# A change to a kernel

A Trainium2 kernel in raw Bass. Each change is traced through the code before it is run; then its result is given, and at the end why.

## The inputs

From the reference program:

~~~python
kernel_name = 'mk_recurrent_d1_jaxref_r4_60df3b'
~~~

The reference program's inputs, by name, type and shape:

~~~text
L0_attn_x: float32 [8, 512, 256]
L0_attn_w_q: float32 [256, 256]
L0_attn_w_k: float32 [256, 256]
L0_attn_w_v: float32 [256, 256]
L0_ffn_wqkv: float32 [2, 256, 1536]
L0_ffn_q_scale: float32 [2, 64]
L0_ffn_k_scale: float32 [2, 64]
L0_ffn_wo: float32 [2, 512, 256]
L0_ffn_ln_g: float32 [2, 256]
L0_ffn_ln_b: float32 [2, 256]
L0_ffn_w1: float32 [2, 256, 1364]
L0_ffn_b1: float32 [2, 1364]
L0_ffn_w2: float32 [2, 682, 256]
L0_ffn_b2: float32 [2, 256]
~~~

## The kernel

This version passes the check below. Parts that the changes do not touch are left out, as marked.

~~~python
from contextlib import ExitStack
import numpy as np
import concourse.bass as bass
from concourse import mybir
ALU = mybir.AluOpType
ACT = mybir.ActivationFunctionType
AX = mybir.AxisListType
F32 = mybir.dt.float32
F32R = mybir.dt.float32r
BF16 = mybir.dt.bfloat16
P = 128
B, N, D = 8, 512, 256
TT = N // P
KD = D // P
HEADS, DH = 8, 64
INNER = HEADS * DH
HID = int(D * 4 * 2 / 3)
HFULL = HID // P
HREM = HID - HFULL * P
HT = HFULL + 1
W1T = 2 * HFULL + 1
GATE0 = 64
LAYERS = 2
QK_SCALE = 8.0
EPS = 1e-5
XW = 2 * (N + 4)
X1 = N + 4
NLE = "natural_log_exp_and_others"
def ge(engine, sem, value):
    if not isinstance(value, int) or value > 0:
        engine.wait_ge(sem, value)
# ... lines 32 to 35 left out
def h_view(xT, b):
    return xT[:, bass.ds(b, 1), 0:2 * (X1 - 1)].rearrange("p b (k c) -> p (b k) c", k=KD)[:, :, 0:N]
# ... lines 38 to 41 left out
def start_at_zero(nc, semaphores):
    with nc.Block() as block:
        @block.sync
        def _(sp):
            for s in semaphores:
                sp.sem_clear(s)
def attention_block(nc, io, xT, ident, identb, epsc):
    ctx = ExitStack()
    with ctx:
        def sb(name, shape, dt=F32):
            return ctx.enter_context(nc.sbuf_tensor(name, shape, dt))
        def pb(name):
            return ctx.enter_context(nc.psum_tensor(name, [P, 512], F32))
        def sem(name):
            return ctx.enter_context(nc.semaphore("a_" + name))
# ... lines 57 to 61 left out
        cosT = sb("a_cos", [P, TT, D])
        sinT = sb("a_sin", [P, TT, D])
# ... lines 64 to 76 left out
        V = sb("a_v", [P, TT, D])
# ... lines 78 to 93 left out
        S = {n: sem(n) for n in names}
# ... lines 95 to 98 left out
        scale = 1.0 / np.sqrt(D)
# ... lines 100 to 106 left out
        def _(sp):
# ... lines 108 to 113 left out
            def step(i, front, back):
                if front and not (isinstance(i, int) and i == B - 1):
                    ge(sp, S["xn"], i + 1)
                    sp.dma_start(at(x_in[:, :, :].unsqueeze(1), 0), x_v[bass.ds(i + 1, 1)].rearrange("b p t d -> p b t d")).then_inc(S["x_in0"], 16)
                if back:
                    ge(sp, S["o_sb"], TT * i)
                    sp.dma_start(s_v[bass.ds(i - 1, 1)].rearrange("b p t d -> p b t d"), O[:, :, :].unsqueeze(1)).then_inc(S["out_dma"], 16)
# ... lines 121 to 127 left out
        def _(pool):
            pool.wait_ge(S["c_in"], 48)
            def step(i, front, back):
                if front:
                    for t in range(TT):
                        ge(pool, S["proj_sb"], TILES * i + t + 1)
                        ge(pool, S["rot_done"], TT * i + t - 1)
                        src = raw[:, t % 2, :].rearrange("p (q c s) -> p q c s", q=2, s=2)
                        dst = t2[:, t % 2, :].rearrange("p (q c s) -> p q c s", q=2, s=2)
                        tab = sinT[:, t, :].rearrange("p (c s) -> p c s", s=2).unsqueeze(1).broadcast_to([P, 2, D // 2, 2])
                        pool.tensor_tensor(dst[:, :, :, 0], src[:, :, :, 1], tab[:, :, :, 0], ALU.mult).then_inc(S["t2_done"], 1)
                        pool.tensor_tensor(dst[:, :, :, 1], src[:, :, :, 0], tab[:, :, :, 1], ALU.mult).then_inc(S["t2_done"], 1)
            pipeline(pool, step)
        @block.scalar
        def _(act):
# ... lines 143 to 165 left out
            def softmax(i, t):
                w = (t + 1) * P
                ge(act, S["m_bias"], TT * (i - 1) + t + 1)
                act.activation(Pr[:, t, 0:w], psS[t % 2][:, 0:w], ACT.Exp, bias=nb[:, t:t + 1], scale=scale,
                               accum_out=sums[:, t:t + 1]).then_inc(S["exp_done"], 1)
            def out(i, t):
# ... lines 172 to 175 left out
                act.activation(O[:, t, :], psO[:, 0:D], ACT.Copy, scale=rinv[:, t:t + 1]).then_inc(S["o_sb"], 1)
            def step(i, front, back):
# ... lines 178 to 201 left out
                if front:
                    for t in range(TT):
                        ge(act, S["qkT_ps"], TT * i + t + 1)
                        act.activation(QK[:, :, t * P:(t + 1) * P], psT[:, :].rearrange("p (a c) -> p a c", c=P), ACT.Copy).then_inc(S["qkT_sb"], 1)
# ... lines 206 to 209 left out
        def _(dve):
            dve.wait_ge(S["w_hi"], 1)
            dve.tensor_tensor(wlo[:, :, :], wst[:, :, :], whi[:, :, :].bitcast(F32), ALU.subtract).then_inc(S["w_lo"], 1)
# ... lines 213 to 227 left out
            def low(i):
                ge(dve, S["xT_ps"], i + 1)
                ge(dve, S["xT_hi"], KD * (i + 1))
                for k in range(KD):
                    dve.tensor_tensor(hlo[:, k, :], ring[k][:, :], hhi[:, k, :].bitcast(F32), ALU.subtract).then_inc(S["xT_lo"], 1)
# ... lines 233 to 235 left out
            def rotate(i, t):
                ge(dve, S["proj_sb"], TILES * i + t + 1)
                r = rot[:, t, :].rearrange("p (q d) -> p q d", q=2)
                tab = cosT[:, t, :].unsqueeze(1).broadcast_to([P, 2, D])
                dve.tensor_tensor(r, raw[:, t % 2, :].rearrange("p (q d) -> p q d", q=2), tab, ALU.mult).then_inc(S["t1_done"], 1)
                ge(dve, S["t1_done"], TT * i + t + 1)
                ge(dve, S["t2_done"], 2 * (TT * i + t + 1))
                dve.tensor_tensor(rot[:, t, :], rot[:, t, :], t2[:, t % 2, :], ALU.add).then_inc(S["rot_done"], 1)
            def maxima(i, t):
# ... lines 245 to 248 left out
                dve.tensor_scalar(nb[:, t:t + 1], mx[:, t:t + 1], -scale, None, ALU.mult).then_inc(S["m_bias"], 1)
# ... lines 250 to 256 left out
            def step(i, front, back):
                if front:
                    norm(i)
                if back:
                    maxima(i, 0)
                    maxima(i, 1)
                    inverse(i, 0)
                if front:
                    low(i)
                if back:
                    p_copy(i, 0)
                    inverse(i, 1)
                    maxima(i, 2)
                    p_copy(i, 1)
                if front:
                    rotate(i, 0)
                if back:
                    inverse(i, 2)
                    maxima(i, 3)
                    p_copy(i, 2)
                if front:
                    rotate(i, 1)
                if back:
                    inverse(i, 3)
                    p_copy(i, 3)
                if front:
                    rotate(i, 2)
                    rotate(i, 3)
            pipeline(dve, step)
        @block.tensor
        def _(pe):
            pe.wait_ge(S["w_in"], 48)
# ... lines 289 to 305 left out
            def project(i, t):
# ... lines 307 to 318 left out
                last.then_inc(S["proj_ps"], 1)
# ... lines 320 to 325 left out
            def scores(i, t):
# ... lines 327 to 333 left out
                last.then_inc(S["s_ps"], 1)
# ... lines 335 to 349 left out
            def step(i, front, back):
# ... lines 351 to 378 left out
                if front:
                    for t in range(TT):
                        qk_transposes(i, t)
# ... lines 382 to 396 stand in the diff
        w1_hi = sb("w1_hi", [P, KD, W1T * P], F32R)
# ... lines 398 to 412 stand in the diff
        tmp = sb("tmp", [P, 2, QKW])
        sq, t2 = tmp[:, 0, :], tmp[:, 1, :]
# ... lines 415 to 419 left out
        rn = sb("rn", [P, TT, 2 * HEADS])
        sc8 = sb("sc8", [P, TT, HEADS])
# ... lines 422 to 436 stand in the diff
        nb = sb("nb", [P, 2, TT])
        sums = sb("sums", [P, 2, TT])
# ... lines 439 to 441 left out
        psP = pb("psP", 2)
        psF = pb("psF", 2)
# ... lines 444 to 450 stand in the diff
                 "f_hi f_lo w1_ps gelu_done u_done w2_ps x_ffn").split()
        S = {n: sem(n) for n in names}
        start_at_zero(nc, S.values())
        block = ctx.enter_context(nc.Block())
# ... lines 455 to 509 stand in the diff
            def scale_k(i, t):
                n = TT * i + t + 1
                ge(pool, S["rot_done"], n)
# ... lines 513 to 534 stand in the diff
                        pr = Pr[:, h % 2, :].rearrange("p (t c) -> p t c", t=TT)
                        pool.tensor_tensor(pr[:, 0, P:2 * P], pr[:, 0, P:2 * P], rinv[:, h % 2, 0:1].broadcast_to([P, P]), ALU.mult)
                        pool.tensor_tensor(pr[:, 1:TT, :], pr[:, 1:TT, :], along(rinv[:, h % 2, 1:TT], 2 * P), ALU.mult).then_inc(S["p_done"], 1)
            pipeline(pool, step)
# ... lines 539 to 552 stand in the diff
                    ge(act, S["proj_ps"], n + 1)
                    if c == 0 and t >= 2:
                        ge(act, S["rot_done"], TT * i + t - 1)
                    dst = raw[:, t % 2, c * INNER:(c + 1) * INNER] if c < 2 else V[:, t, :]
                    act.activation(dst, ring[(t + c) % 2][:, :], ACT.Copy).then_inc(S["proj_sb"], 1)
                    if c == 1:
                        ge(act, S["proj_sb"], n + 1)
                        ge(act, S["ssq_done"], TT * i + t)
                        act.activation(sq, raw[:, t % 2, :], ACT.Square).then_inc(S["sq_done"], 1)
                ge(act, S["clamped"], TT * i + t + 1)
                act.activation(lnq[:, t, :], ssq[:, t, :], ACT.Ln).then_inc(S["lnq_done"], 1)
                ge(act, S["lnq_done"], TT * i + t + 1)
                act.activation(rn[:, t, :], lnq[:, t, :], ACT.Exp, scale=-0.5).then_inc(S["rn_done"], 1)
            def high(b, n):
                ge(act, S["proj_ps"], 3 * TT * (n - 1))
                act.activation(hhi[:, :, :], h_view(xT, b), ACT.Copy).then_inc(S["h_hi"], 1)
            def q_evac(i, t):
                ge(act, S["qT_ps"], TT * i + t + 1)
                for par in range(2):
# ... lines 572 to 588 stand in the diff
            def softmax(i, h):
# ... lines 590 to 592 left out
                for t in range(TT):
                    c0 = P if t == 0 else 0
# ... lines 595 to 614 stand in the diff
                    ge(act, S["hn_done"], i)
                    act.activation(fhi[:, :, :], dF, ACT.Copy).then_inc(S["f_hi"], 1)
                if attn:
                    q_evac(i, 1)
# ... lines 619 to 630 stand in the diff
                    for h in range(HEADS + 3):
                        if 2 <= h < HEADS + 2:
# ... lines 633 to 638 stand in the diff
                            act.activation(OT[:, pair, :], ring[pair % 2][:, :], ACT.Copy).then_inc(S["o_sb"], 1)
            high(0, 1)
# ... lines 641 to 672 stand in the diff
                ge(dve, S["ssq_done"], n + 1)
                dve.tensor_scalar(ssq[:, t, :], ssq[:, t, :], 1e-24, None, ALU.max).then_inc(S["clamped"], 1)
# ... lines 675 to 723 stand in the diff
                    dve.tensor_scalar(sc8[:, :, :], rn[:, :, 0:HEADS], QK_SCALE, None, ALU.mult)
# ... lines 725 to 735 stand in the diff
                        ps = scores_of[h % 2]
                        if h < HEADS:
                            n = HEADS * i + h + 1
                            ge(dve, S["s_ps"], n)
# ... lines 740 to 742 left out
                            dve.tensor_tensor(nb[:, h % 2, :], mx[:, h % 2, :], nsc8[:, :, h], ALU.mult).then_inc(S["m_bias"], 1)
# ... lines 744 to 746 left out
                        if h < HEADS:
# ... lines 748 to 778 stand in the diff
                    if t == 0 and c == 0:
# ... lines 780 to 783 left out
                    for k in range(KD):
                        for a, w in ((hhi, wq_hi), (hhi, wq_lo), (hlo, wq_hi)):
                            last = pe.matmul(ring[(t + c) % 2][:, :], a[:, k, t * P:(t + 1) * P], w[:, k, c * INNER:(c + 1) * INNER],
                                             start=(m == 0), stop=(m == 3 * KD - 1))
                            m += 1
                    last.then_inc(S["proj_ps"], 1)
            def mean(i):
                ge(pe, S["h_ready"], i)
                for k in range(KD):
                    last = pe.matmul(psF[:, 0:N], ones[:, :], dF[:, k], start=(k == 0), stop=(k == KD - 1))
                last.then_inc(S["mean_ps"], 1)
            def variance(i):
                ge(pe, S["sqF_done"], i)
                for k in range(KD):
                    last = pe.matmul(psF[:, N:2 * N], ones[:, :], sqF[:, k, :], start=(k == 0), stop=(k == KD - 1))
                last.then_inc(S["var_ps"], 1)
            def hidden(i, j, attn):
# ... lines 801 to 813 left out
                last.then_inc(S["w1_ps"], 1)
            def down(i, c, tiles):
# ... lines 816 to 819 left out
                if HT - 1 in tiles:
                    last.then_inc(S["w2_ps"], 1)
# ... lines 822 to 831 left out
            def scores(i, h):
# ... lines 833 to 842 left out
                last.then_inc(S["s_ps"], 1)
# ... lines 844 to 855 left out
            def values(i, h):
                pair, rows = h // 2, slice(h % 2 * DH, (h % 2 + 1) * DH)
# ... lines 858 to 863 left out
                for t in range(TT):
                    w = 2 * P if t < TT - 1 else P
                    last = pe.matmul(ring[pair % 2][rows, t * P:t * P + w], V[:, t, h * DH:(h + 1) * DH], PT[:, h % 2, t * 2 * P:t * 2 * P + w],
# ... lines 867 to 869 left out
            def output(i):
                for a in range(INNER // P):
                    ge(pe, S["o_sb"], HEADS // 2 * i + a + 1)
                    for c in range(KD):
# ... lines 874 to 888 stand in the diff
                    transposes(i, 1)
                    project(i, 3)
                    transposes(i, 2)
                if ffn:
                    hidden(i, 0, attn)
                if attn:
                    transposes(i, 3)
# ... lines 896 to 901 stand in the diff
                    ge(pe, S["x_attn"], KD * i)
                    down(i, 0, range(HT))
                if attn:
                    for h in range(1, HEADS + 3):
                        if h < HEADS:
                            scores(i, h)
                        if 2 <= h < HEADS + 2:
                            if ffn and h == HEADS:
                                ge(pe, S["exp_done"], HEADS * i + HEADS - 1)
                                down(i, 1, range(0, 2))
                            if ffn and h == HEADS + 1:
                                down(i, 1, range(2, HT))
# ... lines 914 to 923 stand in the diff
    with ctx:
        def sb(name, shape, dt=F32):
            return ctx.enter_context(nc.sbuf_tensor("c_" + name, shape, dt))
# ... lines 927 to 931 left out
        ps = [ctx.enter_context(nc.psum_tensor(f"c_ps{j}", [P, TT, D], F32)) for j in range(2)]
        names = "yT x_in0 x_in1 tr silu prod sum out0 out1".split()
        S = {n: ctx.enter_context(nc.semaphore("c_" + n)) for n in names}
# ... lines 935 to 946 left out
        def _(sp):
            def load(i, par):
                b = 2 * i + par
                ge(sp, S["sum"], b - 1)
                for dst, src in ((x_in, x_v), (s_in, s_v)):
                    sp.dma_start(at(dst, par), src[bass.ds(b, 1)].rearrange("b p t d -> p b t d")).then_inc(S[f"x_in{par}"], 16)
            pairs(sp, load)
        @block.gpsimd
        def _(pool):
            def body(i, par):
# ... lines 957 to 959 left out
                pool.tensor_tensor(E[:, par], E[:, par], s_in[:, par], ALU.mult).then_inc(S["prod"], 1)
            pairs(pool, body)
        @block.scalar
        def _(act):
            def store(i, par):
                b = 2 * i + par
                ge(act, S["sum"], b + 1)
                act.dma_start(o_v[bass.ds(b, 1)].rearrange("b p t d -> p b t d"), at(O, par)).then_inc(S[f"out{par}"], 16)
# ... lines 968 to 980 left out
            act.wait_ge(S["out0"], 16 * (B // 2))
            act.wait_ge(S["out1"], 16 * (B // 2))
        @block.vector
        def _(dve):
            def copy(i, par):
                b = 2 * i + par
                ge(dve, S["tr"], b - 1)
                dve.tensor_scalar(yT[:, par], x_view(xT, b), 1.0, None, ALU.mult).then_inc(S["yT"], 1)
            def add_x(i, par):
# ... lines 990 to 992 left out
                dve.tensor_tensor(O[:, par], E[:, par], x_in[:, par], ALU.add).then_inc(S["sum"], 1)
# ... lines 994 to 1003 left out
        def _(pe):
# ... lines 1005 to 1013 left out
def build(nc, io):
    with ExitStack() as ctx:
        xT = ctx.enter_context(nc.sbuf_tensor("xT", [P, B, XW], F32))
        ident = ctx.enter_context(nc.sbuf_tensor("ident", [P, P], F32))
        identb = ctx.enter_context(nc.sbuf_tensor("identb", [P, P], BF16))
        ones = ctx.enter_context(nc.sbuf_tensor("ones", [P, P], F32))
        epsc = ctx.enter_context(nc.sbuf_tensor("eps", [P, 1], F32))
        id_in = ctx.enter_context(nc.semaphore("id_in"))
        id_bf = ctx.enter_context(nc.semaphore("id_bf"))
        with nc.Block() as block:
            @block.sync
            def _(sp):
                sp.dma_start(ident[:, :], io["ident"]).then_inc(id_in, 16)
                sp.wait_ge(id_in, 16)
            @block.vector
            def _(dve):
                dve.memset(ones[:, :], 1.0 / D)
                dve.memset(epsc[:, :], EPS)
                dve.memset(xT[:, :, X1 - 1], 0.0)
                dve.wait_ge(id_in, 16)
# ... lines 1034 to 1041 stand in the diff
    i = np.arange(D // 2, dtype=f)
    theta = np.power(f(10000.0), f(-2.0) * (i - f(1.0)) / f(D)).astype(f)
    pos = np.arange(N, dtype=f)
    ang = pos[:, None] * theta[None, :]
    c, s = np.cos(ang).astype(f), np.sin(ang).astype(f)
    acos = np.repeat(c, 2, axis=1)
    asin = np.stack((s, -s), axis=-1).reshape(N, D)
    half = np.arange(0, DH, 2, dtype=f)
# ... lines 1050 to 1058 left out
    fcos = np.stack([c * xs, c / xs], axis=1)
    fsin = np.stack([s * xs * sign, s / xs * sign], axis=1)
    def rows(a):
# ... lines 1062 to 1068 left out
NAMES = dict(x="L0_attn_x", wq="L0_attn_w_q", wk="L0_attn_w_k", wv="L0_attn_w_v", wqkv="L0_ffn_wqkv", q_scale="L0_ffn_q_scale",
             k_scale="L0_ffn_k_scale", wo="L0_ffn_wo", ln_g="L0_ffn_ln_g", ln_b="L0_ffn_ln_b", w1="L0_ffn_w1", b1="L0_ffn_b1",
             w2="L0_ffn_w2", b2="L0_ffn_b2")
def kernel(**inputs):
# ... lines 1073 to 1076 left out
    arrays, io = {}, {}
# ... lines 1078 to 1081 left out
    for key, a in arrays.items():
        io[key[3:]] = nc.dram_tensor(key, a.shape, mybir.dt.from_np(a.dtype), kind="ExternalInput").ap()
    io["s"] = nc.dram_tensor("scratch_s", (B, N, D), F32, kind="Internal").ap()
    io["out"] = nc.dram_tensor("out_dram", (B, N, D), F32, kind="ExternalOutput").ap()
# ... lines 1086 to 1088 left out
~~~

## The check

Each version is built for the chip and then run in the instruction-level simulator with its race detector on. The run must end, and the outputs must be finite and agree with the reference within bounds. A version can fail by a data race, a semaphore race, a deadlock, NaN or inf, wrong values, a read of memory that it has not written, or a refusal by the build. The simulator fills memory that was never written with NaN and refuses most reads of bytes that still belong to an earlier tile.

## Change 1, to the kernel above

~~~diff
--- before.py
+++ after.py
@@ -382,15 +382,15 @@
                     for t in range(TT, 2 * TT):
                         project(i, t)
             pipeline(pe, step)
-def layer_block(nc, io, layer, xT, ident, identb, ones, epsc):
+def layers_block(nc, io, xT, ident, identb, ones, epsc):
     ctx = ExitStack()
     with ctx:
         def sb(name, shape, dt=F32):
-            return ctx.enter_context(nc.sbuf_tensor(f"l{layer}_{name}", shape, dt))
+            return ctx.enter_context(nc.sbuf_tensor("l_" + name, shape, dt))
         def pb(name, n=1):
-            return ctx.enter_context(nc.psum_tensor(f"l{layer}_{name}", [P, 512 * n], F32))
+            return ctx.enter_context(nc.psum_tensor("l_" + name, [P, 512 * n], F32))
         def sem(name):
-            return ctx.enter_context(nc.semaphore(f"l{layer}_{name}"))
+            return ctx.enter_context(nc.semaphore("l_" + name))
         QKW = 2 * INNER
         wq_hi = sb("wq_hi", [P, KD, 3 * INNER], F32R)
         wq_lo = sb("wq_lo", [P, KD, 3 * INNER], F32R)
@@ -398,15 +398,13 @@
         w1_lo = sb("w1_lo", [P, KD, W1T * P], F32R)
         wo = sb("wo", [P, INNER // P, D])
         w2 = sb("w2", [P, HT, D])
-        gcol = sb("g", [P, KD])
-        bcol = sb("b", [P, KD])
-        b1raw = sb("b1raw", [P, W1T])
-        b1col = sb("b1", [P, W1T])
-        b2col = sb("b2", [P, KD])
-        scl = sb("scl", [P, 2, DH])
-        scls = sb("scls", [P, 2, DH])
-        cosT = sb("cos", [P, TT, 2, DH])
-        sinT = sb("sin", [P, TT, 2, DH])
+        gcol = sb("g", [P, LAYERS, KD])
+        bcol = sb("b", [P, LAYERS, KD])
+        b1raw = sb("b1raw", [P, LAYERS, W1T])
+        b1col = sb("b1", [P, LAYERS, W1T])
+        b2col = sb("b2", [P, LAYERS, KD])
+        cosT = sb("cos", [P, LAYERS, TT, 2, DH])
+        sinT = sb("sin", [P, LAYERS, TT, 2, DH])
         maskT = sb("mask", [P, 2 * P], BF16)
         raw = sb("raw", [P, 2, QKW])
         Pr = raw
@@ -422,15 +420,16 @@
         nsc8 = sb("nsc8", [P, TT, HEADS])
         hhi = sb("hhi", [P, KD, N], F32R)
         hlo = sb("hlo", [P, KD, N], F32R)
-        dF = sb("dF", [P, KD, N])[:, :, :]
-        sqF = sb("sqF", [P, KD, N])
+        FW = sb("FW", [P, 6, N])
+        stage1 = FW[:, :, :].rearrange("p a b -> p (a b)")[:, 0:KD * W1T * P].rearrange("p (k n) -> p k n", k=KD)
+        dF, sqF, G = FW[:, 0:2, :], FW[:, 2:4, :], FW[:, 4:6, :]
         fhi = sb("fhi", [P, KD, N], F32R)
         flo = sb("flo", [P, KD, N], F32R)
         rstdF = sb("rstdF", [P, N])
-        G = sb("G", [P, 2, N])
         U = sb("U", [P, HT, N])
+        scl, scls = (U[:, j, 0:LAYERS * 2 * DH].rearrange("p (l j d) -> p l j d", l=LAYERS, j=2) for j in range(2))
         QT = sb("QT", [P, 2, INNER // P, N])
-        stage = QT[:, :, :, :].rearrange("p a b c -> p (a b c)")
+        stage = QT[:, :, :, :].rearrange("p a b c -> p (a b c)")[:, 0:KD * 3 * INNER].rearrange("p (k n) -> p k n", k=KD)
         KT = sb("KT", [P, INNER // P, N])
         V = sb("V", [P, TT, INNER])
         mx = sb("mx", [P, 2, TT])
@@ -444,7 +443,7 @@
         scores_of = (psS, psF)
         down_of = (psP[:, 0:N], psS[:, 0:N])
         hidden_of = ((psF[:, 0:N], psF[:, N:2 * N]), (ring[0][:, :], ring[1][:, :]))
-        names = ("w_in w_in1 h_ready small tabs w1pad w2pad w2_in wq_hi wq_lo w1_hi w1_lo b1_ps b1_sb zeroed "
+        names = ("wq_in0 wq_in1 w1_in h_ready small tabs w1pad w2pad wo_in w2_in b1pad wq_hi wq_lo w1_hi w1_lo b1_ps b1_sb zeroed "
                  "h_hi h_lo proj_ps proj_sb sq_done ssq_done t1_done t2_done rot_done clamped lnq_done rn_done "
                  "k_scaled sc_done qT_ps qT_sb kT_ps kT_sb s_ps m_red m_bias exp_done rinv_done p_done pT_ps "
                  "pT_sb0 pT_sb1 o_ps o_sb wo_ps x_attn mean_ps d_done sqF_done var_ps lnF_done rstdF_done hn_done "
@@ -455,55 +454,73 @@
         def heads_of(ap, n):
             return ap.rearrange("p (h d) -> p h d", h=n)
         def pipeline(e, step):
-            step(0, True, False)
+            step(0, 0, None)
             with e.Fori(1, B) as i:
-                step(i, True, True)
-            step(B, False, True)
+                step(i, 0, 0)
+            step(B, 1, 0)
+            with e.Fori(B + 1, 2 * B) as i:
+                step(i, 1, 1)
+            step(2 * B, None, 1)
         @block.sync
         def _(sp):
-            st = stage[:, 0:KD * 3 * INNER].rearrange("p (k n) -> p k n", k=KD)
-            sp.dma_start(st, io["wqkv"][layer].rearrange("(k p) n -> p k n", p=P)).then_inc(S["w_in"], 16)
-            sp.dma_start(cosT[:, :, :, :], io["fcos"]).then_inc(S["small"], 16)
-            sp.dma_start(sinT[:, :, :, :], io["fsin"]).then_inc(S["small"], 16)
+            def load_wqkv(layer):
+                for k in range(KD):
+                    sp.dma_start(stage[:, k, :], io["wqkv"][layer, k * P:(k + 1) * P]).then_inc(S[f"wq_in{k}"], 16)
+            def load_w1(layer):
+                w1 = io["w1"][layer].rearrange("(k p) n -> p k n", p=P)
+                for s in range(2):
+                    sp.dma_start(stage1[:, :, s * HFULL * P:(s + 1) * HFULL * P], w1[:, :, s * HID:s * HID + HFULL * P]).then_inc(S["w1_in"], 16)
+                    c = 2 * HFULL * P + s * GATE0
+                    sp.dma_start(stage1[:, :, c:c + HREM], w1[:, :, s * HID + HFULL * P:(s + 1) * HID]).then_inc(S["w1_in"], 16)
+            def load_wo(layer):
+                sp.dma_start(wo[:, :, :], io["wo"][layer].rearrange("(k p) n -> p k n", p=P)).then_inc(S["wo_in"], 16)
+            def load_w2(layer):
+                sp.dma_start(w2[:, 0:HFULL, :], io["w2"][layer, 0:HFULL * P].rearrange("(k p) n -> p k n", p=P)).then_inc(S["w2_in"], 16)
+                sp.dma_start(w2[0:HREM, HFULL, :], io["w2"][layer, HFULL * P:HID]).then_inc(S["w2_in"], 16)
+            load_wqkv(0)
             sp.dma_start(maskT[:, :], io["fmask"]).then_inc(S["small"], 16)
-            for j, n in enumerate(("q_scale", "k_scale")):
-                row = io[n][layer:layer + 1, :]
-                sp.dma_start(scl[:, j, :], row.broadcast_to([P, DH])).then_inc(S["small"], 16)
+            sp.wait_ge(S["b1pad"], 1)
+            for l in range(LAYERS):
+                sp.dma_start(cosT[:, l], io["fcos"]).then_inc(S["small"], 16)
+                sp.dma_start(sinT[:, l], io["fsin"]).then_inc(S["small"], 16)
+                for j, n in enumerate(("q_scale", "k_scale")):
+                    row = io[n][l:l + 1, :]
+                    sp.dma_start(scl[:, l, j, :], row.broadcast_to([P, DH])).then_inc(S["small"], 16)
+                    for s in range(2):
+                        sp.dma_start(scls[:, l, j, s * DH // 2:(s + 1) * DH // 2],
+                                     row[:, (1 - s) * DH // 2:(2 - s) * DH // 2].broadcast_to([P, DH // 2])).then_inc(S["small"], 16)
+                for dst, n in ((gcol, "ln_g"), (bcol, "ln_b"), (b2col, "b2")):
+                    sp.dma_start(dst[:, l, :], io[n][l].rearrange("(k p) -> p k", p=P), allow_slow_non_contiguous=True).then_inc(S["small"], 16)
+                b1 = io["b1"][l]
                 for s in range(2):
-                    sp.dma_start(scls[:, j, s * DH // 2:(s + 1) * DH // 2],
-                                 row[:, (1 - s) * DH // 2:(2 - s) * DH // 2].broadcast_to([P, DH // 2])).then_inc(S["small"], 16)
-            for dst, n in ((gcol, "ln_g"), (bcol, "ln_b"), (b2col, "b2")):
-                sp.dma_start(dst[:, :], io[n][layer].rearrange("(k p) -> p k", p=P), allow_slow_non_contiguous=True).then_inc(S["small"], 16)
-            b1 = io["b1"][layer]
+                    full = b1[s * HID:s * HID + HFULL * P].rearrange("(j p) -> p j", p=P)
+                    sp.dma_start(b1raw[:, l, s * HFULL:(s + 1) * HFULL], full, allow_slow_non_contiguous=True).then_inc(S["small"], 16)
+                    rest = b1[s * HID + HFULL * P:(s + 1) * HID].rearrange("(p j) -> p j", j=1)
+                    sp.dma_start(b1raw[s * GATE0:s * GATE0 + HREM, l, 2 * HFULL:W1T], rest, allow_slow_non_contiguous=True).then_inc(S["small"], 16)
+            load_wo(0)
+            sp.wait_ge(S["w2pad"], 1)
+            load_w2(0)
             sp.wait_ge(S["w1pad"], 1)
-            for s in range(2):
-                full = b1[s * HID:s * HID + HFULL * P].rearrange("(j p) -> p j", p=P)
-                sp.dma_start(b1raw[:, s * HFULL:(s + 1) * HFULL], full, allow_slow_non_contiguous=True).then_inc(S["small"], 16)
-                rest = b1[s * HID + HFULL * P:(s + 1) * HID].rearrange("(p j) -> p j", j=1)
-                sp.dma_start(b1raw[s * GATE0:s * GATE0 + HREM, 2 * HFULL:W1T], rest, allow_slow_non_contiguous=True).then_inc(S["small"], 16)
-            sp.dma_start(wo[:, :, :], io["wo"][layer].rearrange("(k p) n -> p k n", p=P)).then_inc(S["w2_in"], 16)
-            sp.wait_ge(S["w2pad"], 1)
-            sp.dma_start(w2[:, 0:HFULL, :], io["w2"][layer, 0:HFULL * P].rearrange("(k p) n -> p k n", p=P)).then_inc(S["w2_in"], 16)
-            sp.dma_start(w2[0:HREM, HFULL, :], io["w2"][layer, HFULL * P:HID]).then_inc(S["w2_in"], 16)
+            load_w1(0)
+            sp.wait_ge(S["s_ps"], HEADS * B)
+            load_wqkv(1)
+            sp.wait_ge(S["wo_ps"], B)
+            load_wo(1)
             sp.wait_ge(S["w1pad"], 2)
-            st1 = stage[:, 0:KD * W1T * P].rearrange("p (k n) -> p k n", k=KD)
-            w1 = io["w1"][layer].rearrange("(k p) n -> p k n", p=P)
-            for s in range(2):
-                sp.dma_start(st1[:, :, s * HFULL * P:(s + 1) * HFULL * P], w1[:, :, s * HID:s * HID + HFULL * P]).then_inc(S["w_in1"], 16)
-                c = 2 * HFULL * P + s * GATE0
-                sp.dma_start(st1[:, :, c:c + HREM], w1[:, :, s * HID + HFULL * P:(s + 1) * HID]).then_inc(S["w_in1"], 16)
-            sp.wait_ge(S["w_in1"], 64)
-        SMALL = 16 * (3 + 2 * 3 + 3 + 4)
+            load_w1(1)
+            sp.wait_ge(S["w2_ps"], KD * B)
+            load_w2(1)
+        SMALL = 16 * (1 + LAYERS * (2 + 2 * 3 + 3 + 4))
         @block.gpsimd
         def _(pool):
-            pool.wait_ge(S["tabs"], 2)
-            def rotate(i, t):
+            pool.wait_ge(S["tabs"], 2 * LAYERS)
+            def rotate(i, t, l):
                 ge(pool, S["proj_sb"], 3 * (TT * i + t) + 2)
                 ge(pool, S["rot_done"], TT * i + t)
                 for j in range(2):
                     src = raw[:, t % 2, j * INNER:(j + 1) * INNER].rearrange("p (h s d) -> p h s d", h=HEADS, s=2)
                     dst = t2[:, j * INNER:(j + 1) * INNER].rearrange("p (h s d) -> p h s d", h=HEADS, s=2)
-                    tab = sinT[:, t, j, :].rearrange("p (s d) -> p s d", s=2)
+                    tab = sinT[:, l, t, j, :].rearrange("p (s d) -> p s d", s=2)
                     for s in range(2):
                         pool.tensor_tensor(dst[:, :, s, :], src[:, :, 1 - s, :],
                                            tab[:, s, :].unsqueeze(1).broadcast_to([P, HEADS, DH // 2]), ALU.mult).then_inc(S["t2_done"], 1)
@@ -513,22 +530,33 @@
                 ge(pool, S["rn_done"], n)
                 kr = heads_of(rot[:, t, INNER:QKW], HEADS)
                 pool.tensor_tensor(kr, kr, along(rn[:, t, HEADS:2 * HEADS], DH), ALU.mult).then_inc(S["k_scaled"], 1)
-            def step(i, attn, ffn):
-                if attn:
-                    for t in range(2):
-                        rotate(i, t)
-                        scale_k(i, t)
-                if ffn:
+            def step(i, la, lf):
+                attn, ffn = la is not None, lf is not None
+                def normalize():
                     ge(pool, S["rstdF_done"], i)
                     pool.tensor_tensor(dF, dF, rstdF[:, :].unsqueeze(1).broadcast_to([P, KD, N]), ALU.mult).then_inc(S["hn_done"], 1)
-                if attn:
-                    rotate(i, 2)
+                if ffn and la != lf:
+                    normalize()
+                    pool.wait_ge(S["hn_done"], i)
+                if attn and la != lf:
+                    ge(pool, S["wq_lo"], KD * (la + 1))
+                    pool.memset(QT[DH:P, 0, :, :], 0.0)
+                    pool.memset(QT[0:DH, 1, :, :], 0.0).then_inc(S["zeroed"], 1)
+                    pool.wait_ge(S["zeroed"], la + 1)
+                if attn:
+                    for t in range(2):
+                        rotate(i, t, la)
+                        scale_k(i, t)
+                if ffn and la == lf:
+                    normalize()
+                if attn:
+                    rotate(i, 2, la)
                     scale_k(i, 2)
                 if ffn:
                     ge(pool, S["f_hi"], i)
                     pool.tensor_tensor(flo[:, :, :], dF, fhi[:, :, :].bitcast(F32), ALU.subtract).then_inc(S["f_lo"], 1)
                 if attn:
-                    rotate(i, 3)
+                    rotate(i, 3, la)
                     scale_k(i, 3)
                     for h in range(HEADS):
                         ge(pool, S["rinv_done"], HEADS * i + h + 1)
@@ -539,14 +567,15 @@
         @block.scalar
         def _(act):
             act.preload_act_table_set(NLE)
-            act.wait_ge(S["w_in"], 16)
-            st = stage[:, 0:KD * 3 * INNER].rearrange("p (k n) -> p k n", k=KD)
-            act.activation(wq_hi[:, :, :], st, ACT.Copy).then_inc(S["wq_hi"], 1)
-            act.wait_ge(S["w_in1"], 64)
-            act.wait_ge(S["small"], SMALL)
-            st1 = stage[:, 0:KD * W1T * P].rearrange("p (k n) -> p k n", k=KD)
-            for k in range(KD):
-                act.activation(w1_hi[:, k, :], st1[:, k, :], ACT.Copy, scale=gcol[:, k:k + 1]).then_inc(S["w1_hi"], 1)
+            def split_wqkv(layer):
+                ge(act, S["proj_ps"], 3 * TT * B * layer)
+                for k in range(KD):
+                    act.wait_ge(S[f"wq_in{k}"], 16 * (layer + 1))
+                    act.activation(wq_hi[:, k, :], stage[:, k, :], ACT.Copy).then_inc(S["wq_hi"], 1)
+            def split_w1(layer, k):
+                ge(act, S["w1_ps"], HT * B * layer)
+                act.wait_ge(S["w1_in"], 64 * (layer + 1))
+                act.activation(w1_hi[:, k, :], stage1[:, k, :], ACT.Copy, scale=gcol[:, layer, k:k + 1]).then_inc(S["w1_hi"], 1)
             def copies(i, t):
                 for c in range(3):
                     n = 3 * (TT * i + t) + c
@@ -572,17 +601,17 @@
                     rows = slice(par * DH, (par + 1) * DH)
                     last = act.activation(QT[rows, par, :, t * P:(t + 1) * P], psS[rows, 0:512].rearrange("p (a c) -> p a c", c=P), ACT.Copy)
                 last.then_inc(S["qT_sb"], 1)
-            def gelu(i, j):
+            def gelu(i, j, l):
                 u = i - 1
                 ge(act, S["w1_ps"], HT * u + j + 1)
                 if j >= 2:
                     ge(act, S["u_done"], HT * u + j - 1)
                 gate = hidden_of[j % 2][0]
                 if j < HFULL:
-                    act.activation(G[:, j % 2, :], gate, ACT.Gelu, bias=b1col[:, HFULL + j:HFULL + j + 1]).then_inc(S["gelu_done"], 1)
+                    act.activation(G[:, j % 2, :], gate, ACT.Gelu, bias=b1col[:, l, HFULL + j:HFULL + j + 1]).then_inc(S["gelu_done"], 1)
                 else:
                     act.activation(G[0:HREM, j % 2, :], gate[GATE0:GATE0 + HREM, :], ACT.Gelu,
-                                   bias=b1col[GATE0:GATE0 + HREM, 2 * HFULL:W1T]).then_inc(S["gelu_done"], 1)
+                                   bias=b1col[GATE0:GATE0 + HREM, l, 2 * HFULL:W1T]).then_inc(S["gelu_done"], 1)
             def p_evac(i, h):
                 ge(act, S["pT_ps"], HEADS * i + h + 1)
                 act.activation(PT[:, h % 2, 0:512], psP[:, 0:512], ACT.Copy).then_inc(S["pT_sb0"], 1)
@@ -595,20 +624,30 @@
                     last = act.activation(Pr[:, h % 2, t * 2 * P + c0:(t + 1) * 2 * P], ps[:, t * 2 * P + c0:(t + 1) * 2 * P], ACT.Exp,
                                           bias=nb[:, h % 2, t:t + 1], scale=sc8[:, t, h:h + 1], accum_out=sums[:, h % 2, t:t + 1])
                 last.then_inc(S["exp_done"], 1)
-            def step(i, attn, ffn):
-                if attn:
-                    copies(i, 0)
-                    copies(i, 1)
-                if ffn:
+            def step(i, la, lf):
+                attn, ffn = la is not None, lf is not None
+                def square():
                     ge(act, S["d_done"], i)
                     act.activation(sqF[:, :, :], dF, ACT.Square).then_inc(S["sqF_done"], 1)
-                if attn:
-                    q_evac(i, 0)
-                if ffn:
+                def inverse_deviation():
                     ge(act, S["var_ps"], i)
                     act.activation(rstdF[:, :], psF[:, N:2 * N], ACT.Ln, bias=epsc[:, 0:1]).then_inc(S["lnF_done"], 1)
                     ge(act, S["lnF_done"], i)
                     act.activation(rstdF[:, :], rstdF[:, :], ACT.Exp, scale=-0.5).then_inc(S["rstdF_done"], 1)
+                if ffn and la != lf:
+                    square()
+                    inverse_deviation()
+                if attn and la != lf:
+                    split_wqkv(la)
+                if attn:
+                    copies(i, 0)
+                    copies(i, 1)
+                if ffn and la == lf:
+                    square()
+                if attn:
+                    q_evac(i, 0)
+                if ffn and la == lf:
+                    inverse_deviation()
                 if attn:
                     copies(i, 2)
                 if ffn:
@@ -619,12 +658,12 @@
                     copies(i, 3)
                     q_evac(i, 2)
                 if ffn:
-                    gelu(i, 0)
+                    gelu(i, 0, lf)
                 if attn:
                     q_evac(i, 3)
                 if ffn:
                     for j in range(1, HT):
-                        gelu(i, j)
+                        gelu(i, j, lf)
                 if attn:
                     act.preload_act_table_set(NLE)
                     high((i + 1) % B, i + 2)
@@ -633,6 +672,8 @@
                             p_evac(i, h - 2)
                         if h < HEADS:
                             softmax(i, h)
+                        if la != lf and 4 <= h < 4 + KD:
+                            split_w1(la, h - 4)
                         if h >= 3 and h % 2 == 0:
                             pair = (h - 3) // 2
                             ge(act, S["o_ps"], HEADS // 2 * i + pair + 1)
@@ -641,32 +682,18 @@
             pipeline(act, step)
         @block.vector
         def _(dve):
-            dve.memset(b1raw[:, :], 0.0).then_inc(S["w1pad"], 1)
+            dve.memset(b1raw[:, :, :], 0.0).then_inc(S["b1pad"], 1)
             dve.memset(w2[:, HFULL, :], 0.0).then_inc(S["w2pad"], 1)
             dve.memset(U[:, HFULL, :], 0.0)
-            dve.wait_ge(S["small"], SMALL)
-            for c, (tab, s) in enumerate(((cosT, scl), (sinT, scls))):
-                dve.tensor_tensor(tab[:, :, :, :].rearrange("p t j d -> p t (j d)"), tab[:, :, :, :].rearrange("p t j d -> p t (j d)"),
-                                  s[:, :, :].rearrange("p j d -> p (j d)").unsqueeze(1).broadcast_to([P, TT, 2 * DH]), ALU.mult).then_inc(S["tabs"], 1)
-            dve.wait_ge(S["wq_hi"], 1)
-            st = stage[:, 0:KD * 3 * INNER].rearrange("p (k n) -> p k n", k=KD)
-            dve.tensor_tensor(wq_lo[:, :, :], st, wq_hi[:, :, :].bitcast(F32), ALU.subtract).then_inc(S["wq_lo"], 1)
-            dve.wait_ge(S["wq_lo"], 1)
-            st1 = stage[:, 0:KD * W1T * P].rearrange("p (k n) -> p k n", k=KD)
-            dve.memset(st1[:, :, 2 * HFULL * P:], 0.0).then_inc(S["w1pad"], 1)
-            dve.wait_ge(S["w1_hi"], KD)
-            for k in range(KD):
-                last = dve.scalar_tensor_tensor(out=w1_lo[:, k, :], in0=st1[:, k, :], scalar=gcol[:, k:k + 1],
-                                                in1=w1_hi[:, k, :].bitcast(F32), op0=ALU.mult, op1=ALU.subtract)
-            last.then_inc(S["w1_lo"], 1)
-            dve.wait_ge(S["b1_ps"], 1)
-            dve.tensor_tensor(b1col[:, :], psF[:, 0:W1T], b1raw[:, :], ALU.add).then_inc(S["b1_sb"], 1)
-            dve.wait_ge(S["w1_lo"], 1)
-            dve.memset(QT[DH:P, 0, :, :], 0.0)
-            dve.memset(QT[0:DH, 1, :, :], 0.0).then_inc(S["zeroed"], 1)
-            dve.wait_ge(S["tabs"], 2)
-            dve.wait_ge(S["b1_sb"], 1)
-            def rotate(i, t):
+            def split_wqkv(layer):
+                for k in range(KD):
+                    dve.wait_ge(S["wq_hi"], KD * layer + k + 1)
+                    dve.tensor_tensor(wq_lo[:, k, :], stage[:, k, :], wq_hi[:, k, :].bitcast(F32), ALU.subtract).then_inc(S["wq_lo"], 1)
+            def split_w1(layer, k):
+                dve.wait_ge(S["w1_hi"], KD * layer + k + 1)
+                dve.scalar_tensor_tensor(out=w1_lo[:, k, :], in0=stage1[:, k, :], scalar=gcol[:, layer, k:k + 1],
+                                         in1=w1_hi[:, k, :].bitcast(F32), op0=ALU.mult, op1=ALU.subtract).then_inc(S["w1_lo"], 1)
+            def rotate(i, t, l):
                 n = TT * i + t
                 ge(dve, S["sq_done"], n + 1)
                 dve.tensor_reduce(ssq[:, t, :], sq.rearrange("p (h d) -> p h d", d=DH), AX.X, ALU.add).then_inc(S["ssq_done"], 1)
@@ -675,49 +702,56 @@
                 for j in range(2):
                     last = dve.tensor_tensor(heads_of(rot[:, t, j * INNER:(j + 1) * INNER], HEADS),
                                              heads_of(raw[:, t % 2, j * INNER:(j + 1) * INNER], HEADS),
-                                             cosT[:, t, j, :].unsqueeze(1).broadcast_to([P, HEADS, DH]), ALU.mult)
+                                             cosT[:, l, t, j, :].unsqueeze(1).broadcast_to([P, HEADS, DH]), ALU.mult)
                 last.then_inc(S["t1_done"], 1)
                 ge(dve, S["t1_done"], n + 1)
                 ge(dve, S["t2_done"], 4 * (n + 1))
                 dve.tensor_tensor(rot[:, t, :], rot[:, t, :], t2, ALU.add).then_inc(S["rot_done"], 1)
-            def gated(i, j):
+            def gated(i, j, l):
                 u = i - 1
                 ge(dve, S["gelu_done"], HT * u + j + 1)
                 gate, value = hidden_of[j % 2]
                 if j < HFULL:
-                    dve.scalar_tensor_tensor(out=U[:, j, :], in0=value, scalar=b1col[:, j:j + 1], in1=G[:, j % 2, :],
+                    dve.scalar_tensor_tensor(out=U[:, j, :], in0=value, scalar=b1col[:, l, j:j + 1], in1=G[:, j % 2, :],
                                              op0=ALU.add, op1=ALU.mult).then_inc(S["u_done"], 1)
                 else:
-                    dve.scalar_tensor_tensor(out=U[0:HREM, j, :], in0=gate[0:HREM, :], scalar=b1col[0:HREM, 2 * HFULL:W1T],
+                    dve.scalar_tensor_tensor(out=U[0:HREM, j, :], in0=gate[0:HREM, :], scalar=b1col[0:HREM, l, 2 * HFULL:W1T],
                                              in1=G[0:HREM, j % 2, :], op0=ALU.add, op1=ALU.mult).then_inc(S["u_done"], 1)
             def low(b, n):
                 ge(dve, S["h_hi"], n)
                 dve.tensor_tensor(hlo[:, :, :], h_view(xT, b), hhi[:, :, :].bitcast(F32), ALU.subtract).then_inc(S["h_lo"], 1)
-            def add_ffn(i, c):
+            def add_ffn(i, c, l):
                 ge(dve, S["w2_ps"], KD * (i - 1) + c + 1)
-                xk = xT[:, bass.ds(i - 1, 1), c * X1:c * X1 + N]
-                dve.scalar_tensor_tensor(out=xk, in0=down_of[c].unsqueeze(1), scalar=b2col[:, c:c + 1], in1=xk,
+                xk = xT[:, bass.ds(i - 1 - B * l, 1), c * X1:c * X1 + N]
+                dve.scalar_tensor_tensor(out=xk, in0=down_of[c].unsqueeze(1), scalar=b2col[:, l, c:c + 1], in1=xk,
                                          op0=ALU.add, op1=ALU.add).then_inc(S["x_ffn"], 1)
             def k_evac(i, t):
                 ge(dve, S["kT_ps"], TT * i + t + 1)
                 dve.tensor_copy(KT[:, :, t * P:(t + 1) * P], psS[:, 512:1024].rearrange("p (a c) -> p a c", c=P)).then_inc(S["kT_sb"], 1)
-            def step(i, attn, ffn):
-                if attn:
-                    rotate(i, 0)
-                if ffn:
+            def step(i, la, lf):
+                attn, ffn = la is not None, lf is not None
+                def less_mean():
                     ge(dve, S["mean_ps"], i)
                     for k in range(KD):
                         last = dve.tensor_tensor(dF[:, k], dF[:, k], psF[:, 0:N], ALU.subtract)
                     last.then_inc(S["d_done"], 1)
-                if attn:
-                    rotate(i, 1)
+                if ffn and la != lf:
+                    less_mean()
+                if attn and la != lf:
+                    split_wqkv(la)
+                if attn:
+                    rotate(i, 0, la)
+                if ffn and la == lf:
+                    less_mean()
+                if attn:
+                    rotate(i, 1, la)
                     k_evac(i, 0)
-                    rotate(i, 2)
+                    rotate(i, 2, la)
                     k_evac(i, 1)
-                    rotate(i, 3)
+                    rotate(i, 3, la)
                     k_evac(i, 2)
                 if ffn:
-                    gated(i, 0)
+                    gated(i, 0, lf)
                 if attn:
                     k_evac(i, 3)
                     ge(dve, S["rn_done"], TT * (i + 1))
@@ -725,11 +759,13 @@
                     dve.tensor_scalar(nsc8[:, :, :], rn[:, :, 0:HEADS], -QK_SCALE, None, ALU.mult).then_inc(S["sc_done"], 1)
                 if ffn:
                     for j in range(1, HT):
-                        gated(i, j)
+                        gated(i, j, lf)
+                if attn and la != lf:
+                    dve.memset(stage1[:, :, 2 * HFULL * P:], 0.0).then_inc(S["w1pad"], 1)
                 if attn:
                     low((i + 1) % B, i + 2)
                 if not attn:
-                    add_ffn(i, 0)
+                    add_ffn(i, 0, lf)
                 else:
                     ge(dve, S["sc_done"], i + 1)
                     for h in range(HEADS + 2):
@@ -748,31 +784,38 @@
                             ge(dve, S["exp_done"], HEADS * i + h + 1)
                             dve.reciprocal(rinv[:, h % 2, :], sums[:, h % 2, :]).then_inc(S["rinv_done"], 1)
                         if h == 0 and ffn:
-                            add_ffn(i, 0)
+                            add_ffn(i, 0, lf)
+                        if la != lf and 4 <= h < 4 + KD:
+                            split_w1(la, h - 4)
                 if ffn:
-                    add_ffn(i, 1)
+                    add_ffn(i, 1, lf)
                 if attn:
                     ge(dve, S["wo_ps"], i + 1)
                     for k in range(KD):
-                        xk = xT[:, bass.ds(i, 1), k * X1:k * X1 + N]
+                        xk = xT[:, bass.ds(i - B * la, 1), k * X1:k * X1 + N]
                         dve.tensor_tensor(xk, xk, psP[:, k * N:(k + 1) * N].unsqueeze(1), ALU.add).then_inc(S["x_attn"], 1)
+                    if la != lf:
+                        dve.wait_ge(S["b1_ps"], la + 1)
+                        dve.tensor_tensor(b1col[:, la, :], psF[:, 0:W1T], b1raw[:, la, :], ALU.add).then_inc(S["b1_sb"], 1)
                     ge(dve, S["x_attn"], KD * (i + 1))
-                    dve.tensor_scalar(dF, h_view(xT, i), 1.0, None, ALU.mult).then_inc(S["h_ready"], 1)
+                    dve.tensor_scalar(dF, h_view(xT, i - B * la), 1.0, None, ALU.mult).then_inc(S["h_ready"], 1)
             low(0, 1)
+            dve.wait_ge(S["small"], SMALL)
+            for l in range(LAYERS):
+                for tab, s in ((cosT, scl), (sinT, scls)):
+                    rows = tab[:, l].rearrange("p t j d -> p t (j d)")
+                    dve.tensor_tensor(rows, rows, s[:, l].rearrange("p j d -> p (j d)").unsqueeze(1).broadcast_to([P, TT, 2 * DH]), ALU.mult).then_inc(S["tabs"], 1)
+            dve.wait_ge(S["tabs"], 2 * LAYERS)
             pipeline(dve, step)
         @block.tensor
         def _(pe):
-            pe.wait_ge(S["w_in1"], 64)
-            pe.wait_ge(S["small"], SMALL)
-            st1 = stage[:, 0:KD * W1T * P].rearrange("p (k n) -> p k n", k=KD)
-            for j in range(W1T):
-                for k in range(KD):
-                    last = pe.matmul(psF[:, j:j + 1], st1[:, k, j * P:(j + 1) * P], bcol[:, k:k + 1], start=(k == 0), stop=(k == KD - 1))
-            last.then_inc(S["b1_ps"], 1)
-            pe.wait_ge(S["wq_lo"], 1)
-            pe.wait_ge(S["b1_sb"], 1)
-            pe.wait_ge(S["w2_in"], 48)
-            pe.wait_ge(S["zeroed"], 1)
+            def b1_columns(layer):
+                ge(pe, S["exp_done"], HEADS * (B * layer + 1))
+                pe.wait_ge(S["w1_in"], 64 * (layer + 1))
+                for j in range(W1T):
+                    for k in range(KD):
+                        last = pe.matmul(psF[:, j:j + 1], stage1[:, k, j * P:(j + 1) * P], bcol[:, layer, k:k + 1], start=(k == 0), stop=(k == KD - 1))
+                last.then_inc(S["b1_ps"], 1)
             def project(i, t):
                 for c in range(3):
                     n = 3 * (TT * i + t) + c
@@ -874,15 +917,21 @@
                         last = pe.matmul(psP[:, c * N:(c + 1) * N], wo[:, a, c * P:(c + 1) * P], OT[:, a, :],
                                          start=(a == 0), stop=(a == INNER // P - 1))
                 last.then_inc(S["wo_ps"], 1)
-            def step(i, attn, ffn):
+            def step(i, la, lf):
+                attn, ffn = la is not None, lf is not None
+                if ffn and la != lf:
+                    mean(i)
+                    variance(i)
+                if attn and la != lf:
+                    pe.wait_ge(S["wq_lo"], KD * (la + 1))
                 if attn:
                     project(i, 0)
-                if ffn:
+                if ffn and la == lf:
                     mean(i)
                 if attn:
                     project(i, 1)
                     transposes(i, 0)
-                if ffn:
+                if ffn and la == lf:
                     variance(i)
                 if attn:
                     project(i, 2)
@@ -896,6 +945,9 @@
                 if ffn:
                     for j in range(1, HT):
                         hidden(i, j, attn)
+                if attn and la != lf:
+                    pe.wait_ge(S["small"], SMALL)
+                    pe.wait_ge(S["zeroed"], la + 1)
                 if attn:
                     scores(i, 0)
                 if ffn:
@@ -914,10 +966,15 @@
                             p_transposes(i, h - 2, ffn)
                         if h >= 3:
                             values(i, h - 3)
+                    if la != lf:
+                        pe.wait_ge(S["wo_in"], 16 * (la + 1))
                     output(i)
+                    if la != lf:
+                        b1_columns(la)
+                        pe.wait_ge(S["w1_lo"], KD * (la + 1))
+                        pe.wait_ge(S["w2_in"], 32 * (la + 1))
                 else:
                     down(i, 1, range(HT))
-            pe.wait_ge(S["w1_lo"], 1)
             pipeline(pe, step)
 def combine_block(nc, io, xT, ident):
     ctx = ExitStack()
@@ -1034,8 +1091,7 @@
                 dve.tensor_copy(identb[:, :], ident[:, :]).then_inc(id_bf, 1)
                 dve.wait_ge(id_bf, 1)
         attention_block(nc, io, xT, ident, identb, epsc)
-        for layer in range(LAYERS):
-            layer_block(nc, io, layer, xT, ident, identb, ones, epsc)
+        layers_block(nc, io, xT, ident, identb, ones, epsc)
         combine_block(nc, io, xT, ident)
 def shape_constants():
     f = np.float32
~~~

### Trace

1. Hunks in order.
- Signature: one `layers_block` for both layers.
- Buffers: `gcol`, `bcol`, `b1raw`, `b1col`, `b2col`, `cosT`, `sinT` gain a `LAYERS` axis.
- `FW` [P,6,N] holds `dF`, `sqF`, `G`, with `stage1` over them; `scl`, `scls` become views of `U[:, 0]`, `U[:, 1]`; `stage` is cut to 3072 columns of `QT`.
- New semaphores: `wq_in0`, `wq_in1`, `w1_in`, `wo_in`, `b1pad`.
- `pipeline`: i runs 0 to 16; `la != lf` at i = 0, 8, 16.
- SP: loaders, layer-1 reloads, new `SMALL`.
- Pool: `normalize` first and `QT` memsets at boundary steps.
- ACT and DVE: `split_wqkv`, `split_w1`, reordered norm; DVE `stage1` pad memset and `b1col` add inside the step, table scaling after `low(0, 1)`.
- PE: `b1_columns` into `psF`; prologue waits moved into the step.
- `build`: one call.

2. Shapes and space. HID = 682, HFULL = 5, HREM = 42, HT = 6, W1T = 11. `stage1` is 2·11·128 = 2816 of 3072 columns. It covers `dF` (0 to 1023), `sqF` (1024 to 2047) and `G` up to column 2815. `scl` takes 2·2·64 = 256 of 512 columns. `cosT` and `sinT` each grow by 2048 bytes per partition; `scl` and `scls` free 1024; the small columns add about 112. Net growth is near 3.1 KiB; lines 415 to 419 and 439 to 441 are left out, so no total can be formed.

3. `SMALL`. SP issues one mask DMA, then per layer 2 tables, 2·(1+2) scales, 3 columns and 4 `b1` pieces: 15. Total 31, and 16·(1+2·15) = 496 matches. All waits are for the full count. `wq_in{k}` gets one DMA per layer (16, 32), `w1_in` four (64, 128), `w2_in` two (32, 64), `wo_in` one.

4. `scl`/`scls` inside `U`. DVE reads them in the table scaling, then `dve.wait_ge(S["tabs"], 2 * LAYERS)` precedes the pipeline. The first `gated` write to `U[:, 0]` is at i = 1, after that wait. The memset touches only `U[:, HFULL]`, disjoint columns.

5. Can `load_wqkv(1)` overwrite `QT` in use? It waits `s_ps >= 64`, the last scores of i = 7, which follow all `q_evac` writes through `qT_sb` (lines 833 to 842 are left out). Pool then waits `wq_lo >= KD * (la + 1)` (2, then 4) before the memsets; `wq_lo` follows `wq_hi`, so both readers of `stage` are done. Can ACT's `q_evac(8, 0)` write `QT` before those memsets end? Pool's `wait_ge(S["zeroed"], la + 1)` precedes `rotate`; `t2_done` feeds `rot_done`, which feeds the transposes and `qT_ps`. The chain holds, and the partitions are disjoint anyway. `split_wqkv(1)` waits `proj_ps >= 96` = 3·4·8 before it overwrites `wq_hi`, and `wq_lo` sits behind `wq_hi`.

6. Pad memset of `stage1`. For k = 0 it writes columns 1280 to 1407 (`sqF`); for k = 1, 2688 to 2815 (`G[:, 1]`). At i = 0 nothing used `FW` before. At i = 8 the `sqF` reader, `variance(8)`, is upstream of `gated` via `var_ps`, `hn_done`, `w1_ps`, `gelu_done`. The last `G[:, 1]` reader is `gated(8, 5, 0)`, the DVE instruction directly before the memset, reading partitions 0 to 41. No wait on `u_done` lies between: a same-engine write after read. The Trainium skill, "PSUM — Partial Sum Buffer", calls the VectorE queue strict FIFO; its "VectorE: DVE Perf Modes" page warns only of read after write on one engine. A later write trailing an earlier read in one in-order pipe cannot reach the bytes first, but this stays the thinnest edge.

7. `load_w1(1)` waits `w1pad >= 2`, the memset at i = 8, which completes after all `gated(8, ·)`. Last readers of `dF`: ACT's `fhi` copy and Pool's `flo`, both feeding `hidden` (lines 801 to 813 left out), hence upstream of `gelu_done`. The DMA rewrites part of the pad after the memset has signalled. Pad columns 42 to 63 and 106 to 127 of tile 10 stay zero, so no NaN enters `w1_hi`.

8. `split_w1`. ACT waits `w1_ps >= 48` = 6·8, the last `hidden` of i = 8, and `w1_in`. At i = 0 `gcol` needs `small`: DVE waited `SMALL` before its pipeline, and ACT is behind DVE through `m_bias`. `w1pad` = 1 comes at DVE's i = 0 before the h loop, and SP's earlier waits (`b1pad`, `w2pad`) are met by DVE's first instructions, so no cycle arises. DVE at h = 4 waits `w1_hi`, which ACT raises after `softmax(i, 4)`; that needs `m_bias` for h = 4, issued earlier in DVE's h = 4 trip.

9. Is `stage1` fully read before `dF` is written at the end of the step? DVE waits `b1_ps >= la + 1` (PE's reads done) and `w1_hi` (ACT's reads done). Its own `split_w1` reads finish before `x_attn`, which it waits on. Later ACT writes to `sqF` and `G` follow `h_ready`.

10. `b1_columns` writes `psF[:, 0:11]`, bank 0 of `psF`, after `exp_done >= 8` or 72, so the last softmax (h = 7, `psF`) is done. Each column is a group closed before the next `start=True`, which clears bits, not data. DVE's read precedes `h_ready` on an in-order engine, so `mean(i+1)` into that bank comes after. The dropped `b1_sb` wait: ACT's `gelu` and DVE's `gated` read `b1col` only after `h_ready` and `w1_ps`. `b1col[:, 1]` is a separate slot from the layer-0 values used at i = 8.

11. Boundary i = 8 for cycles. PE: `mean(8)` needs `h_ready >= 8` from DVE's i = 7. DVE `less_mean` raises `d_done`, ACT `square`, PE `variance`, ACT `inverse_deviation`, then `split_wqkv(1)`; DVE follows; PE gets `wq_lo >= 4`. Pool's `normalize` needs only `rstdF_done`. `load_wo(1)` waits `wo_ps >= 8`; PE waits `wo_in >= 32` before `output(8)`. `load_w2(1)` waits `w2_ps >= 16`, raised at `down(8, 1, ·)` before PE's wait `w2_in >= 64`. At i = 16 `attn` is false and the order equals mean, variance, hidden, down.

12. Layer hand-over in `xT`. At i = 7 `high((i + 1) % B, 9)` reads batch 0, whose layer-0 `add_ffn` ran at i = 1, many ordered steps earlier. At i = 8, `high(1, 10)`; batch 1 finished at i = 2. At i = 14, batch 7, finished at i = 8. Indices: `add_ffn` at i = 8, l = 0 gives 7; i = 9, l = 1 gives 0; i = 16 gives 7; `i - B * la` gives 0 to 7. Counters run on unbroken since `u = i - 1`. In the second loop `(i + 1) % B` is 2 to 7, then 0, in range.

13. Weighing. No count mismatch, cycle or unwritten read appeared. The riskiest new access is `load_w1(1)` over `FW`, closed by `sp.wait_ge(S["w1pad"], 2)`. Residual risks, in order: the 3 KiB of extra SBUF at build, then the unwaited memset after `gated(8, 5, 0)` being flagged as a race. The forecast is a pass.

Verdict before the run: it passes the check (chance of passing: 62 in 100).

### Result

The version failed with a data race.

~~~text
RaceCondition: Single-core race (core 0)
WRITE(l_FW) without proper synchronization with prior op READ(l_FW) which is DVE instruction #1014, but this WRITE is only synchronized with DVE instructions through #1012.
Prior Instruction I-2839 : DVE TensorScalarPtr wait:S[l_gelu_done]>=48 out=[dt.float32@l_U_set+2560:[[3072, 42], [1, 512]]] in=[dt.float32@l_ring0_set:[[512, 42], [1, 512]], dt.float32@l_b1_set+10:[[22, 42], [1, 1]], dt.float32@l_FW_set+2560:[[3072, 42], [1, 512]]] op0=AluOpType.add reverse0=False op1=AluOpType.mult reverse1=False apply_transpose=False is_tensor_scalar_addr=False is_scalar_tensor_tensor=True is_tensor_tensor_scan=False negate_second_output=False  update:S[l_u_done]++1
Current Instruction I-2840 : DVE Memset out=[dt.float32@l_FW_set+1280:[[3072, 128], [1408, 2], [1, 128]]] mode=Const constant=0  update:S[l_w1pad]++1
~~~

## Trying a fix

Step 6 found this edge. Prior I-2839, DVE #1014, is `gated(8, 5, 0)` reading `G[:, 1]` at `l_FW`+2560; the `w1pad` memset I-2840 is covered only through #1012. A wait for `u_done` 48, which is `HT * i`, must stand between them.

~~~diff
--- before.py
+++ after.py
@@ -762,4 +762,5 @@
                         gated(i, j, lf)
                 if attn and la != lf:
+                    ge(dve, S["u_done"], HT * i)
                     dve.memset(stage1[:, :, 2 * HFULL * P:], 0.0).then_inc(S["w1pad"], 1)
                 if attn:
~~~

The added wait asks for 0 at i = 0, which `ge` skips, and 48 at i = 8, exactly what `gated(8, 5, 0)` raises. It waits only on earlier DVE instructions, so no cycle arises and no space is used. `load_w1(1)` stays behind the memset through `w1pad`. What remains is a second fault later in step 8 or in layer 1, such as the shared `FW` or the dropped `b1_sb` wait; both look ordered through `h_ready` and `b1_ps`. Chance of passing: 84 in 100.

The patched version passed the check.

The run bears out the cause and the forecast, and nothing hidden behind the first fault showed. The patch cures the fault: the memset now starts only after `gated(8, 5, 0)` has completed. It gives up only the overlap of those two DVE instructions at i = 8, adds nothing at i = 0, and keeps the merged layers and the shared `FW`. The patched version was not run on a chip.

## Why change 1 failed

The rule comes from the message: for the check, a DVE write needs proper synchronization (a wait or an explicit drain) after an earlier DVE instruction's read of the same bytes, even though both run on one engine. Before the change `G` had its own buffer, and the pad memset wrote into `QT`, behind `dve.wait_ge(S["wq_lo"], 1)`.

Harm on a chip is unsettled. The Trainium skill, "VectorE: DVE Perf Modes", says an instruction that is not held starts earlier; the stale data that it reports there was measured for a read after a write, and this pair is a write after a read.

The trace in hindsight. Step 6 found the exact pair and columns, then dismissed it: "A later write trailing an earlier read in one in-order pipe cannot reach the bytes first". A FIFO queue fixes issue order, and "warns only of read after write" closes the step on the absence of a warning.

The removed prologue showed the need. `dve.wait_ge(S["wq_lo"], 1)` stood between DVE's read of `st` and the pad memset, and `dve.wait_ge(S["w1_lo"], 1)` stood before the `QT` memsets. The `QT` memsets, moved to Pool, got a wait on `wq_lo`; the pad memset got none. No step listed these two removed waits.

Step 7's "completes after all `gated(8, ·)`" names the same pair; the repair puts a wait between the two. Step 13 called `load_w1(1)` over `FW` the riskiest new access, but the flagged access is the pad memset. It also ranked SBUF growth above the race, although the failing version built and ran far enough to reach the race. The trace's counts 496, 96, 48 and 2816 recount correctly.

To carry over. When a change overlays a staging view on live buffers and moves a memset into the loop, find the last reader of the overlapped columns and require a wait, direct or through a chain, or an explicit drain, that orders the write after it, also when the reader is the previous instruction on the same engine. A same-engine wait in the removed block is a sign that the moved write needs one too, placed after the last reader of the bytes it now overwrites.
